# A change to a kernel

A Trainium2 kernel in Tile for eight cores. Each change is traced through the code before it is run; then its result is given, and at the end why.

## The inputs

From the reference program:

~~~python
kernel_name = 'mk_seq_preln_d2_jaxref_r4_d866c9'
~~~

The reference program's inputs, by name, type and shape, before any split over the cores:

~~~text
L0_attn_x: bfloat16 [16, 512, 256]
L0_attn_w_qkv: bfloat16 [256, 768]
L0_attn_b_qkv: bfloat16 [768]
L0_attn_w_out: bfloat16 [256, 256]
L0_attn_b_out: bfloat16 [256]
L0_ffn_U1: bfloat16 [256, 64]
L0_ffn_V1: bfloat16 [64, 1024]
L0_ffn_b1: bfloat16 [1024]
L0_ffn_U2: bfloat16 [1024, 64]
L0_ffn_V2: bfloat16 [64, 256]
L0_ffn_b2: bfloat16 [256]
L1_attn_Wqkv: bfloat16 [16, 48]
L1_attn_bqkv: bfloat16 [48]
L1_attn_Wr: bfloat16 [256, 256]
L1_attn_br: bfloat16 [256]
L1_ffn_w_up: bfloat16 [1024, 256]
L1_ffn_w_down: bfloat16 [256, 1024]
~~~

## The kernel

This version passes the check below. Parts that the changes do not touch are left out, as marked.

~~~python
import numpy as np
from concourse import mybir
from concourse.kernels.custom_comms.operand import get_peer_info
from concourse.libnrt import ArmIdentity
F32 = mybir.dt.float32
BF = mybir.dt.bfloat16
ACT = mybir.ActivationFunctionType
ALU = mybir.AluOpType
AX = mybir.AxisListType
# ... lines 10 to 19 stand in the diff
    def load(self):
        nc, ins, cp = self.nc, self.ins, self.cp
        sp, ac = nc.sync, nc.scalar
        self.x = cp.tile([128, 8, 256], BF, name="x_in")
        xs = ins["L0_attn_x"]
        def ldx(s, h, eng):
            eng.dma_start(
# ... lines 27 to 29 left out
        def mat(key, rows, n, eng):
            t = cp.tile([128, rows // 128, n], BF, name="m_" + key)
            eng.dma_start(out=t[:], in_=ins[key][:, :].rearrange("(k p) n -> p k n", p=128))
# ... lines 33 to 38 left out
        self.idf = cp.tile([128, 128], F32, name="idf")
        self.ident = cp.tile([128, 128], BF, name="ident")
        ldx(0, 0, sp)
        ac.dma_start(out=self.idf[:], in_=ident[:, :])
        ldx(0, 1, sp)
        self.wqkv = mat("L0_attn_w_qkv", 256, 768, ac)
        self.bqkv = row("L0_attn_b_qkv", 768, ac)
        self.bq0 = self.wk.tile([128, 768], BF, name="bq0", bufs=1)
        ac.dma_start(out=self.bq0[:], in_=ins["L0_attn_b_qkv"][:].partition_broadcast(128))
# ... lines 48 to 50 left out
        self.wdT = cp.tile([128, 8, 256], BF, name="wdT")
        sp.dma_start_transpose(out=self.wuT[:], in_=ins["L1_ffn_w_up"][:, :])
        sp.dma_start_transpose(out=self.wdT[:], in_=ins["L1_ffn_w_down"][:, :])
        self.mhalf = cp.tile([128, 4], F32, name="mhalf")
        nc.gpsimd.memset(self.mhalf[:], -0.5)
        self.phalf = cp.tile([128, 4], F32, name="phalf")
        nc.gpsimd.memset(self.phalf[:], 0.5)
        self.ones1 = cp.tile([1, 512], BF, name="ones1")
        nc.gpsimd.memset(self.ones1[:], 1.0)
        self.QK = {s: cp.tile([128, 4, 2, 16, 32], BF, name=f"QK{s}") for s in range(2)}
# ... lines 61 to 72 left out
        self.V = {}
        for l in range(2):
            for s in range(2):
                self.V[l, s] = cp.tile([128, 4, 16, 17], BF, name=f"V{l}{s}")
        self.QT = {s: cp.tile([128, 4, 2, 512], BF, name=f"QT{s}") for s in range(2)}
        self.AT = {s: cp.tile([128, 4, 256], BF, name=f"AT{s}") for s in range(2)}
        xt = {s: cp.tile([128, 4, 256], F32, name=f"X{s}") for s in range(2)}
        self.X = {(k, s): xt[s] for k in range(3) for s in range(2)}
        self.xnT = {s: cp.tile([128, 2, 512], BF, name=f"xnT{s}") for s in range(2)}
# ... lines 82 to 84 left out
        self.H = {s: self.QK[s][:].rearrange("p a b c d -> p (a b c d)").rearrange("p (f n) -> p f n", f=8) for s in range(2)}
# ... lines 86 to 92 left out
    def load2(self):
        nc, ins, cp = self.nc, self.ins, self.cp
        sp = nc.sync
# ... lines 96 to 109 left out
        self.wo = mat("L0_attn_w_out", 256, 256)
        self.bo = row("L0_attn_b_out", 256)
        self.U1 = mat("L0_ffn_U1", 256, 64)
        self.V1 = cp.tile([65, 1024], BF, name="V1")
        sp.dma_start(out=self.V1[0:64, :], in_=ins["L0_ffn_V1"][:, :])
        sp.dma_start(out=self.V1[64:65, :], in_=ins["L0_ffn_b1"][:].rearrange("(o n) -> o n", o=1))
        self.U2 = mat("L0_ffn_U2", 1024, 64)
        self.V2 = cp.tile([65, 256], BF, name="V2")
        sp.dma_start(out=self.V2[0:64, :], in_=ins["L0_ffn_V2"][:, :])
        sp.dma_start(out=self.V2[64:65, :], in_=ins["L0_ffn_b2"][:].rearrange("(o n) -> o n", o=1))
        W = ins["L1_attn_Wqkv"]
# ... lines 121 to 123 left out
        for qk in range(2):
# ... lines 125 to 147 left out
        self.bv = cp.tile([128, 16], BF, name="bv")
        sp.dma_start(out=self.bv[:], in_=bq[32:48].partition_broadcast(128))
        self.Wr = mat("L1_attn_Wr", 256, 256)
        self.br = row("L1_attn_br", 256)
# ... lines 152 to 154 left out
    def tern_sum(self):
        nc = self.nc
        self.tsum = self.cp.tile([128, 2], F32, name="tsum")
        for i, w in enumerate((self.wuT, self.wdT)):
            nc.scalar.activation(
                self.y[:].rearrange("p a b -> p (a b)"), w[:].rearrange("p a b -> p (a b)"), ACT.Abs,
                accum_out=self.tsum[:, i:i + 1],
            )
    def tern(self):
        nc, cp = self.nc, self.cp
        ps = self.ps.tile([128, 512], F32, name="mm", tag="mm")
        nc.tensor.matmul(ps[:, 0:2], lhsT=self.onesf[:], rhs=self.tsum[:], start=True, stop=True)
        thr = cp.tile([128, 2], F32, name="thr")
        nthr = cp.tile([128, 2], F32, name="nthr")
        nc.vector.tensor_scalar(thr[:], ps[:, 0:2], 0.5 / (1024 * 256), None, op0=ALU.mult)
        nc.vector.tensor_scalar(nthr[:], ps[:, 0:2], -0.5 / (1024 * 256), None, op0=ALU.mult)
        neg = self.y[:].rearrange("p a b -> p (a b)")
        for i, w in enumerate((self.wuT, self.wdT)):
            wf = w[:].rearrange("p a b -> p (a b)")
            nc.vector.tensor_scalar(neg, wf, nthr[:, i:i + 1], None, op0=ALU.is_lt)
            nc.vector.scalar_tensor_tensor(
                out=wf, in0=wf, scalar=thr[:, i:i + 1], in1=neg, op0=ALU.is_gt, op1=ALU.subtract
            )
    def ln(self, src, s, extra=None, act=False, its=(0, 4)):
        nc, wk = self.nc, self.wk
        a, b = its
        n = b - a
# ... lines 182 to 208 stand in the diff
                    )
                else:
                    (nc.gpsimd if i2 else nc.vector).tensor_scalar(
                        xn[:, it, :], src(it), rs[:, k:k + 1], nb[:, k:k + 1], op0=ALU.mult, op1=ALU.add
                    )
# ... lines 214 to 285 stand in the diff
                    nc.tensor.transpose(
# ... lines 287 to 296 stand in the diff
        (384, ((3, 3, 1), (2, 2, 2))),
    )
    BASE = (0, 384, 896, 1280)
    OFF = {
        (1, 1): 0, (0, 0): 128, (0, 1): 256, (0, 2): 384, (0, 3): 512, (1, 2): 640, (1, 3): 768,
        (3, 3): 896, (2, 2): 1024, (2, 3): 1152,
    }
    CS = ((0,), (1, 2))
    def sc_mm(self, t, s, g, hh, c, rows):
        QT, r0 = self.QT[s], 32 * hh
        off = 0
        for jb, q0, nq in self.CH[c][1]:
            w = 128 * nq
            self.nc.tensor.matmul(
                t[:, off:off + w],
                lhsT=QT[r0:r0 + rows, g, 1, 128 * jb:128 * jb + 128],
                rhs=QT[r0:r0 + rows, g, 0, 128 * q0:128 * q0 + w],
                start=off == 0, stop=True, skip_group_check=True,
            )
            off += w
    def newP(self, l, s, g):
        self.P[l, s, g] = self.pp.tile([128, 4, 1280], BF, name="P", tag="P")
    def den(self, s, g, c):
        nc = self.nc
# ... lines 321 to 342 stand in the diff
            v = P[:, 0:3, a:b]
# ... lines 344 to 353 stand in the diff
        v = P[:, :, o:o + 256]
        nc.gpsimd.affine_select(
            out=v, in_=v, pattern=[[0, 8], [1, 128]], compare_op=ALU.is_gt if strict else ALU.is_ge,
            fill=1.0 if strict else 0.0, base=0, channel_multiplier=-1,
# ... lines 358 to 363 stand in the diff
        if l == 1:
            for i in range(2):
                it = 2 * half + i
                for jb in range(it + 1, 4):
                    nc.tensor.matmul(
                        O[:, i, :, :].rearrange("p h d -> p (h d)"), lhsT=self.onesP[:],
                        rhs=V[:, jb, 4 * g:4 * g + 4, :].rearrange("p h d -> p (h d)"),
                        start=first, stop=True, skip_group_check=True,
                    )
                    first = False
        for hh in range(4):
            h = 4 * g + hh
            P = self.P[l, s, g][:, hh, :]
            for i in range(2):
                it = 2 * half + i
                for jb in range(it + 1):
                    o = self.OFF[jb, it]
                    nc.tensor.matmul(
                        O[:, i, hh, :], lhsT=P[:, o:o + 128], rhs=V[:, jb, h, :],
# ... lines 383 to 393 stand in the diff
        nc.vector.reciprocal(rl[:, 0:n, :], O[:, :, :, 16])
        nc.vector.tensor_tensor(
            self.AT[s][:, a:a + n, 64 * g:64 * g + 64].rearrange("p t (h d) -> p t h d", d=16), O[:, :, :, 0:16],
            rl[:, 0:n, :].unsqueeze(3).to_broadcast([128, n, 4, 16]), op=ALU.mult,
        )
# ... lines 399 to 412 stand in the diff
                    nc.tensor.transpose(
                        pt[:, kt, i2, :], self.AT[s][:, 2 * half + i2, 128 * kt:128 * kt + 128], self.ident[:]
                    )
# ... lines 416 to 421 stand in the diff
                for kt in range(2):
                    nc.tensor.matmul(
                        p[:, i2, :], lhsT=self.atT[s][:, kt, 128 * it:128 * it + 128], rhs=w[:, kt, :],
                        start=kt == 0 and i2 == 0, stop=False, skip_group_check=True,
                    )
                nc.tensor.matmul(
                    p[:, i2, :], lhsT=self.ones1[:, 0:128], rhs=b[:], start=False, stop=True, skip_group_check=True
                )
            nc.vector.tensor_tensor(
# ... lines 431 to 446 stand in the diff
            nc.scalar.activation(H[:, f0:f0 + k, c:c + n], p[:].rearrange("p (k n) -> p k n", n=n), act)
# ... lines 448 to 455 stand in the diff
                p[0:64, 0:n], lhsT=self.U1[:, kt, :], rhs=self.xnT[s][:, kt, c:c + n], start=kt == 0, stop=kt == 1
            )
        nc.vector.tensor_copy(self.PT[s][0:64, c:c + n], p[0:64, 0:n])
        H = self.H[s]
        def mm(dst, f, c, n, st):
            nc.tensor.matmul(
# ... lines 462 to 468 stand in the diff
                p[0:64, 0:n], lhsT=self.U2[:, f, :], rhs=H[:, f, c:c + n], start=f == 0, stop=f == 7
# ... lines 470 to 475 stand in the diff
                nc.tensor.matmul(
                    p[:, i2, :], lhsT=self.QTT[s][:, 128 * it:128 * it + 128], rhs=self.V2[:],
                    start=i2 == 0, stop=True, skip_group_check=True,
                )
            nc.vector.tensor_tensor(
                self.X[1, s][:, 2 * half:2 * half + 2, :], p[:], X[:, 2 * half:2 * half + 2, :], op=ALU.add
            )
    def qkv1(self, s, its=(0, 4)):
# ... lines 484 to 499 stand in the diff
                    p[:, 128 * kt:128 * kt + 128], lhsT=self.xnT[s][:, kt, 128 * it:128 * it + 128], rhs=self.bdv[:],
                    start=kt == 0, stop=True, skip_group_check=True,
                )
            nc.vector.tensor_tensor(
# ... lines 504 to 534 stand in the diff
                nc.tensor.matmul(
# ... lines 536 to 561 stand in the diff
        for g in range(4):
            O = self.op.tile([128, 4, 4, 17], F32, name="O", tag="O")
            first = True
            for it in range(4):
                w = 128 * (it + 1)
                nk = w if l == 0 else 512
                for hh in range(4):
                    r0 = 32 * hh
                    t = self.sp.tile([128, 512], F32, name="sc", tag="dd", bufs=3)
                    nc.tensor.matmul(
                        t[:, 0:w], lhsT=QT[r0:r0 + 16, g, 0, 128 * it:w], rhs=QT[r0:r0 + 16, g, 1, 0:w],
# ... lines 573 to 576 left out
                        t2 = self.sp.tile([128, 512], F32, name="sc", tag="den", bufs=2)
# ... lines 578 to 598 left out
                    P = sl.tile([128, 512], BF, name="Pb", tag="Pb")
                    nc.scalar.activation(P[:, 0:nk], S[:, 0:nk], ACT.Exp, scale=0.25, bias=nm[:])
                    pt = self.ps.tile([128, 4, 128], BF, name="tp", tag="mm")
                    for jb in range(nk // 128):
                        nc.tensor.transpose(pt[:, jb, :], P[:, 128 * jb:128 * jb + 128], self.ident[:])
                    PT = sl.tile([128, 4, 128], BF, name="PTs", tag="PTs")
                    nc.vector.tensor_copy(PT[:, 0:nk // 128, :], pt[:, 0:nk // 128, :])
                    for jb in range(nk // 128):
                        nc.tensor.matmul(
                            O[:, it, hh, :], lhsT=PT[:, jb, :], rhs=V[:, jb, 4 * g + hh, :],
                            start=first, stop=True, skip_group_check=True,
                        )
                        first = False
            self.norm(O, s, g, 0, 4)
    def redo(self):
# ... lines 614 to 627 stand in the diff
        nc.vector.tensor_reduce(out=okm[:], in_=self.ok[:].rearrange("p a b -> p (a b)"), axis=AX.X, op=ALU.min)
        ps = self.ps.tile([128, 512], F32, name="mm", tag="mm")
        nc.tensor.matmul(ps[0:1, 0:1], lhsT=okm[:], rhs=self.onesf[:, 0:1], start=True, stop=True)
        self.fl = self.cp.tile([1, 16], F32, name="fl")
        nc.vector.tensor_copy(self.fl[:], ps[0:1, 0:1].to_broadcast([1, 16]))
# ... lines 633 to 638 left out
    def send(self, cc, sem, s, its):
        nc, tc = self.nc, self.tc
        a, b = its
        stage = self.stage[s, a]
        engines = [mybir.EngineType.Pool, mybir.EngineType.SP]
        arms = {}
        for k in range(128):
            arm = ArmIdentity(k, n=128)
            arms[arm.logical] = arm
        for arm in tc.SwitchCoreId(engines, n=128):
            rank = arm.logical % 8
            root = arms[arm.logical - rank]
            mine = self.y[:, 4 * s + a:4 * s + b, :]
            if rank:
                peer = get_peer_info(arm.pa, root.pa)
                cc.remote_dma(
                    stage[rank, :, :], mine.rearrange("p t d -> p (t d)"), remote_sem=sem, pid=peer.peer_pid,
                    routing_id=peer.peer_routing_id, dma_engine_mask=peer.peer_dma_mask,
                )
            else:
                inc = 0
                for r in range(1, 8):
                    inc += bin(get_peer_info(arms[arm.logical + r].pa, root.pa).peer_dma_mask).count("1")
                nc.sync.dma_start(out=self.rows(0, s, a, b), in_=mine)
                cc.wait_inc(sem, inc, acquire=[stage[:, :, :]])
                for r in range(1, 8):
                    nc.sync.dma_start(
                        out=self.rows(r, s, a, b), in_=stage[r, :, :].rearrange("p (t d) -> p t d", d=256)
                    )
    def rows(self, r, s, a, b):
        return self.out[2 * r + s, 128 * a:128 * b, :].rearrange("(t p) d -> p t d", p=128)
    def flags(self, cc, sem):
        nc, wk = self.nc, self.wk
        self.flag()
        cc.remote_dma_broadcast_einops(self.fls[:], self.fl[:], remote_sem=sem, repeat="R p f -> S p R f")
        cc.wait_inc(sem, 16, acquire=[self.fls[:]])
        fm = wk.tile([1, 1], F32, name="fm", bufs=1)
        nc.vector.tensor_reduce(out=fm[:], in_=self.fls[:].rearrange("p a b -> p (a b)"), axis=AX.X, op=ALU.min)
        self.fi = self.cp.tile([1, 1], mybir.dt.int32, name="fi")
        nc.vector.tensor_copy(self.fi[:], fm[:])
    def again(self, rv):
        nc, tc = self.nc, self.tc
        with tc.If(rv < TRIG), tc.sbuf_pool(name="ev", bufs=1) as ev:
            with tc.sbuf_pool(name="sl", bufs=2) as self.sl:
                self.redo()
            every = ev.tile([128, 8, 2048], BF, name="every")
            mine = self.y[:].rearrange("p t d -> p (t d)")
            with tc.collective(replica_groups=[list(range(8))], shared_outs=[every[:]], sems=1) as cc:
                (recv,) = cc.sems
# ... lines 688 to 762 stand in the diff
        with (
            tc.sbuf_pool(name="cp", bufs=1) as self.cp,
            tc.sbuf_pool(name="wk", bufs=2) as self.wk,
            tc.psum_pool(name="ps", bufs=2) as self.ps,
            tc.psum_pool(name="sp", bufs=2) as self.sp,
            tc.psum_pool(name="op", bufs=1) as self.op,
# ... lines 769 to 775 stand in the diff
    K(tc, ins, outs).run()
~~~

## The check

Each version is built for the chip and then run in the instruction-level simulator with its race detector on. The run must end, and the outputs must be finite and agree with the reference within bounds. A version can fail by a data race, a semaphore race, a deadlock, NaN or inf, wrong values, a read of memory that it has not written, or a refusal by the build. The simulator fills memory that was never written with NaN and refuses most reads of bytes that still belong to an earlier tile. Tile gives a tile its slot at its first write; tiles of one tag take their slots in the order in which the code first writes them, while other ready work may be reordered; a deadlock over slots is found when the kernel is built.

## Change 1, to the kernel above

~~~diff
--- before.py
+++ after.py
@@ -10,10 +10,111 @@
 SEQ = ("core_a", "core_b", "hbm")
 def input_shard_spec():
     return {"L0_attn_x": (SEQ, None, None)}
+SWITCH = 4.0
 SHIFT = 87.0
 SMAX = 174.0
 TRIG = 128
+MANUAL = {mybir.EngineType.Activation, mybir.EngineType.PE, mybir.EngineType.DVE}
 LIMIT = float(np.exp(SMAX - SHIFT - 0.5))
+class Weave:
+    def __init__(self):
+        self.clk = {}
+        self.done = {}
+        self.table = None
+        self.held = {}
+        self.cap = {"O": 1, "mm": 1, "dd": 2}
+    def blocked(self, r):
+        if r[0] == "lock":
+            return self.held.get(r[1], 0) >= self.cap[r[1]]
+        return r[1] not in self.done
+    def run(self, *streams):
+        live = []
+        def start(gen, serial, t):
+            st = [gen, serial, t, None]
+            if advance(st):
+                live.append(st)
+        def advance(st):
+            while True:
+                try:
+                    r = next(st[0])
+                except StopIteration:
+                    return False
+                if isinstance(r, list):
+                    st[3] = r
+                    return True
+                if r[0] in ("need", "lock"):
+                    if self.blocked(r):
+                        st[3] = r
+                        return True
+                    grant(st, r)
+                elif r[0] == "unlock":
+                    self.held[r[1]] -= 1
+                    self.done["free", r[1]] = st[2]
+                elif r[0] == "done":
+                    self.done[r[1]] = self.last if not st[1] else st[2]
+                else:
+                    start(r[1], r[2], self.last if not st[1] else st[2])
+        def grant(st, r):
+            if r[0] == "lock":
+                self.held[r[1]] = self.held.get(r[1], 0) + 1
+                if self.cap[r[1]] == 1:
+                    st[2] = max(st[2], self.done.get(("free", r[1]), 0.0))
+            else:
+                st[2] = max(st[2], self.done[r[1]] + r[2])
+        def plan(st):
+            t = st[2]
+            clk = {}
+            pen = 0
+            for e, c in st[3]:
+                eng = e[0]
+                if eng == "A" and len(e) > 1 and self.table not in (None, e):
+                    c += 1.28
+                    pen = SWITCH
+                b = max(t, clk.get(eng, self.clk.get(eng, 0.0)))
+                t = clk[eng] = b + c
+            return b + pen, t, clk
+        self.last = 0.0
+        for gen, serial in streams:
+            start(gen, serial, 0.0)
+        while live:
+            best = None
+            for st in live:
+                if isinstance(st[3], tuple):
+                    if self.blocked(st[3]):
+                        continue
+                    grant(st, st[3])
+                    st[3] = None
+                    if not advance(st):
+                        live.remove(st)
+                        best = True
+                        break
+                    if isinstance(st[3], tuple):
+                        best = True
+                        break
+                b, t, clk = plan(st)
+                if best is None or b < best[0] - 1e-9:
+                    best = (b, t, clk, st)
+            if best is True:
+                continue
+            assert best, [x[3] for x in live]
+            b, t, clk, st = best
+            self.clk.update(clk)
+            for e, c in st[3]:
+                if e[0] == "A" and len(e) > 1:
+                    self.table = e
+            self.last = t
+            if st[1]:
+                st[2] = t + 0.12
+            if not advance(st):
+                live.remove(st)
+def drain(gen):
+    for r in gen:
+        if isinstance(r, tuple) and r[0] == "spawn":
+            drain(r[1])
+def ac(n, k=1, psum=True):
+    return k * (0.055 if psum else 0.095) + n * 0.000833
+def dv(n, k=1, rate=1):
+    return k * 0.067 + n / 960 / rate
 class K:
     def __init__(self, tc, ins, outs):
         self.tc, self.nc, self.ins, self.out = tc, tc.nc, ins, outs[0]
@@ -182,27 +283,36 @@
         mv = wk.tile([128, 4, 2], F32, name="mv", tag="mv", bufs=4)
         st = wk.tile([128, 4, 6], F32, name="st", tag="st", bufs=4)
         for it in range(a, b):
+            yield [("V", 0.34)]
             nc.vector.bn_stats(st[:, it - a, :], src(it))
+        yield [("V", 0.08 * n)]
         for it in range(a, b):
             nc.vector.bn_aggr(mv[:, it - a, :], st[:, it - a, :])
         rs = wk.tile([128, 4], F32, name="rs", tag="rs", bufs=4)
         if act:
+            yield [("Ars", 0.1)]
             nc.scalar.activation(rs[:, 0:n], mv[:, 0:n, 1], ACT.Abs_reciprocal_sqrt, bias=self.eps[:, 0:1])
         else:
+            yield [("P", 0.4 + n * 0.24 * (1 if extra is None else 2))]
             nc.gpsimd.tensor_scalar(rs[:, 0:n], mv[:, 0:n, 1], 1e-5, None, op0=ALU.add)
             nc.gpsimd.tensor_tensor(rs[:, 0:n], rs[:, 0:n], self.mhalf[:, 0:n], op=ALU.pow)
-        if extra is not None:
-            rs = extra(mv, rs, n)
+            if extra is not None:
+                a_ = self.rms(mv, rs, n)
+                yield [("V", 0.6)]
+                rs = extra(a_, rs, n)
         nb = wk.tile([128, 4], F32, name="nb", tag="nb", bufs=4)
+        yield [("V", 0.08)]
         nc.vector.scalar_tensor_tensor(
             out=nb[:, 0:n], in0=mv[:, 0:n, 0], scalar=-1.0, in1=rs[:, 0:n], op0=ALU.mult, op1=ALU.mult
         )
         xn = wk.tile([128, 4, 256], BF, name="xn", tag="xn", bufs=2)
         for half in range(n // 2):
+            yield ("lock", "mm")
             pt = self.ps.tile([128, 2, 2, 128], BF, name="tp", tag="mm")
             for i2 in range(2):
                 k = 2 * half + i2
                 it = a + k
+                yield [("A", 0.3) if i2 and act else ("P", 0.55) if i2 else ("V", 0.3), ("T", 0.25)]
                 if i2 and act:
                     nc.scalar.activation(
                         xn[:, it, :], src(it), ACT.Identity, scale=rs[:, k:k + 1], bias=nb[:, k:k + 1]
@@ -214,72 +324,82 @@
                 for kt in range(2):
                     nc.tensor.transpose(pt[:, kt, i2, :], xn[:, it, 128 * kt:128 * kt + 128], self.ident[:])
             c = 128 * a + 256 * half
+            yield [("V", 0.4)]
             nc.vector.tensor_copy(self.xnT[s][:, :, c:c + 256], pt[:].rearrange("p k i c -> p k (i c)"))
-    def qkv0(self, s, first=False):
-        self.qkv0_ln(s, first)
-        for it in range(4):
-            self.qkv0_mm(s, it)
-        self.qkv0_fin(s)
-    def qkv0_ln(self, s, first=False):
+            yield ("unlock", "mm")
+    def rms(self, mv, rs, n):
+        nc = self.nc
+        a = self.wk.tile([128, 4], F32, name="ra", tag="ra", bufs=2)
+        nc.gpsimd.tensor_tensor(a[:, 0:n], mv[:, 0:n, 1], self.phalf[:, 0:n], op=ALU.pow)
+        nc.gpsimd.tensor_tensor(a[:, 0:n], a[:, 0:n], rs[:, 0:n], op=ALU.mult)
+        return a
+    def qkv0(self, s, fast=False):
         nc, wk = self.nc, self.wk
-        self.fast = fast = s == 0 and first
         if fast:
             nc.gpsimd.tensor_scalar(
                 self.bq0[:, 256:512], self.bq0[:, 256:512], -2.0, 0.0, op0=ALU.mult, op1=ALU.add
             )
-        self.ln(lambda it: self.x[:, 4 * s + it, :], s, act=fast)
-        self.nrm = wk.tile([128, 4, 32], F32, name="nrm", tag="nrm", bufs=2)
-    def qkv0_mm(self, s, it):
-        nc, wk = self.nc, self.wk
-        QK, V, nrm, fast = self.QK[s], self.V[0, s], self.nrm, self.fast
-        for c, (o, n) in enumerate(((0, 512), (512, 256))):
-            p = self.ps.tile([128, 512], F32, name="mm", tag="mm")
-            for kt in range(2):
-                nc.tensor.matmul(
-                    p[:, 0:n], lhsT=self.xnT[s][:, kt, 128 * it:128 * it + 128], rhs=self.wqkv[:, kt, o:o + n],
-                    start=kt == 0, stop=fast and kt == 1,
-                )
-            if not fast:
-                nc.tensor.matmul(
-                    p[:, 0:n], lhsT=self.ones1[:, 0:128], rhs=self.bqkv[:, o:o + n], start=False, stop=True
-                )
-            pv = p[:, 0:n].rearrange("p (h d) -> p h d", d=16)
-            bv = self.bq0[:, o:o + n].rearrange("p (h d) -> p h d", d=16)
-            if c == 0 and fast:
-                nc.vector.tensor_tensor(QK[:, it, 0, :, 0:16], pv[:, 0:16, :], bv[:, 0:16, :], op=ALU.add)
-                nc.vector.scalar_tensor_tensor(
-                    out=QK[:, it, 1, :, 0:16], in0=pv[:, 16:32, :], scalar=-2.0, in1=bv[:, 16:32, :],
-                    op0=ALU.mult, op1=ALU.add,
-                )
-            elif c == 0:
-                nc.vector.tensor_copy(QK[:, it, 0, :, 0:16], pv[:, 0:16, :])
-                nc.scalar.mul(QK[:, it, 1, :, 0:16], pv[:, 16:32, :], -2.0)
-            elif fast:
-                nc.vector.tensor_tensor(V[:, it, :, 0:16], pv[:, 0:16, :], bv[:, 0:16, :], op=ALU.add)
-            else:
-                nc.scalar.copy(V[:, it, :, 0:16], pv[:, 0:16, :])
-        sq = wk.tile([128, 2, 16, 16], F32, name="sq", tag="sq", bufs=2)
-        for qk in range(2):
-            v = QK[:, it, qk, :, 0:16]
-            if fast and qk == 0:
-                nc.scalar.activation(sq[:, qk, :, :], v, ACT.Square)
-            else:
-                nc.gpsimd.tensor_tensor(sq[:, qk, :, :], v, v, op=ALU.mult)
-        nc.vector.tensor_reduce(
-            out=nrm[:, it, :], in_=sq[:].rearrange("p q h d -> p (q h) d"), axis=AX.X, op=ALU.add
-        )
-    def qkv0_fin(self, s):
-        nc, wk = self.nc, self.wk
-        QK, V, nrm, fast = self.QK[s], self.V[0, s], self.nrm, self.fast
+        yield from self.ln(lambda it: self.x[:, 4 * s + it, :], s, act=fast)
+        nrm = wk.tile([128, 4, 32], F32, name="nrm", tag="nrm", bufs=2)
+        QK, V = self.QK[s], self.V[0, s]
+        for it in range(4):
+            for c, (o, n) in enumerate(((0, 512), (512, 256))):
+                yield [("T", n * 0.0018), ("V", 0.35 * (2 - c))] if fast else [
+                    ("T", n * 0.003), *([] if c else [("V", 0.35)]), ("A", 0.27)]
+                p = self.ps.tile([128, 512], F32, name="mm", tag="mm")
+                for kt in range(2):
+                    nc.tensor.matmul(
+                        p[:, 0:n], lhsT=self.xnT[s][:, kt, 128 * it:128 * it + 128], rhs=self.wqkv[:, kt, o:o + n],
+                        start=kt == 0, stop=fast and kt == 1,
+                    )
+                if not fast:
+                    nc.tensor.matmul(
+                        p[:, 0:n], lhsT=self.ones1[:, 0:128], rhs=self.bqkv[:, o:o + n], start=False, stop=True
+                    )
+                pv = p[:, 0:n].rearrange("p (h d) -> p h d", d=16)
+                bv = self.bq0[:, o:o + n].rearrange("p (h d) -> p h d", d=16)
+                if c == 0 and fast:
+                    nc.vector.tensor_tensor(QK[:, it, 0, :, 0:16], pv[:, 0:16, :], bv[:, 0:16, :], op=ALU.add)
+                    nc.vector.scalar_tensor_tensor(
+                        out=QK[:, it, 1, :, 0:16], in0=pv[:, 16:32, :], scalar=-2.0, in1=bv[:, 16:32, :],
+                        op0=ALU.mult, op1=ALU.add,
+                    )
+                elif c == 0:
+                    nc.vector.tensor_copy(QK[:, it, 0, :, 0:16], pv[:, 0:16, :])
+                    nc.scalar.mul(QK[:, it, 1, :, 0:16], pv[:, 16:32, :], -2.0)
+                elif fast:
+                    nc.vector.tensor_tensor(V[:, it, :, 0:16], pv[:, 0:16, :], bv[:, 0:16, :], op=ALU.add)
+                else:
+                    nc.scalar.copy(V[:, it, :, 0:16], pv[:, 0:16, :])
+            sq = wk.tile([128, 2, 16, 16], F32, name="sq", tag="sq", bufs=2)
+            yield [("A", 0.3)] if fast else [("P", 1.3)]
+            for qk in range(2):
+                v = QK[:, it, qk, :, 0:16]
+                if fast and qk == 0:
+                    nc.scalar.activation(sq[:, qk, :, :], v, ACT.Square)
+                else:
+                    nc.gpsimd.tensor_tensor(sq[:, qk, :, :], v, v, op=ALU.mult)
+            yield [("V", 0.6)]
+            nc.vector.tensor_reduce(
+                out=nrm[:, it, :], in_=sq[:].rearrange("p q h d -> p (q h) d"), axis=AX.X, op=ALU.add
+            )
         lo = wk.tile([128, 4, 32], F32, name="lo", tag="lo", bufs=2)
-        for qk, o in ((0, 16), (1, 19)):
-            n_, l_ = nrm[:, :, 16 * qk:16 * qk + 16], lo[:, :, 16 * qk:16 * qk + 16]
-            sl = [QK[:, :, qk, :, o + j] for j in range(3)]
-            nc.vector.tensor_copy(sl[0], n_)
-            nc.vector.tensor_tensor(l_, n_, sl[0], op=ALU.subtract)
-            nc.vector.tensor_copy(sl[1], l_)
-            nc.vector.tensor_tensor(sl[2], l_, sl[1], op=ALU.subtract)
+        yield [("V", 1.2)]
+        for step in range(4):
+            for qk, o in ((0, 16), (1, 19)):
+                n_, l_ = nrm[:, :, 16 * qk:16 * qk + 16], lo[:, :, 16 * qk:16 * qk + 16]
+                sl = [QK[:, :, qk, :, o + j] for j in range(3)]
+                if step == 0:
+                    nc.vector.tensor_copy(sl[0], n_)
+                elif step == 1:
+                    nc.vector.tensor_tensor(l_, n_, sl[0], op=ALU.subtract)
+                elif step == 2:
+                    nc.vector.tensor_copy(sl[1], l_)
+                else:
+                    nc.vector.tensor_tensor(sl[2], l_, sl[1], op=ALU.subtract)
         for g in range(4):
+            alt = fast and g % 2
+            yield [("T", 0.9), ("A", 0.9) if alt else ("V", 0.6)]
             pt = self.ps.tile([128, 2, 512], BF, name="tp", tag="mm")
             for qk in range(2):
                 for it in range(4):
@@ -287,10 +407,11 @@
                         pt[:, qk, 128 * it:128 * it + 128],
                         QK[:, it, qk, 4 * g:4 * g + 4, :].rearrange("p h d -> p (h d)"), self.ident[:],
                     )
-            if fast and g % 2:
+            if alt:
                 nc.scalar.copy(self.QT[s][:, g, :, :], pt[:])
             else:
                 nc.vector.tensor_copy(self.QT[s][:, g, :, :], pt[:])
+            yield ("done", ("QT", s, g))
     CH = (
         (384, ((1, 1, 1), (0, 0, 2))),
         (512, ((0, 2, 2), (1, 2, 2))),
@@ -321,22 +442,27 @@
         P = self.P[0, s, g]
         n = self.CH[c][0]
         for hh in range(4):
+            yield [("T", 0.15), ("Ars", ac(n))]
             t = self.sp.tile([128, 512], F32, name="sc", tag="den", bufs=2)
             self.sc_mm(t, s, g, hh, c, 22)
             nc.scalar.activation(
                 P[:, hh, self.BASE[c]:self.BASE[c + 1]], t[:, 0:n], ACT.Abs_reciprocal_sqrt, bias=self.eps[:, 1:2]
             )
+        yield ("done", ("D", s, g, c))
     def dots(self, s, g, half):
         nc = self.nc
-        P = self.P[0, s, g]
         for c in self.CS[half]:
             n = self.CH[c][0]
+            yield ("need", ("D", s, g, c), 0.2)
+            P = self.P[0, s, g]
             for hh in (3, 0, 1, 2):
+                yield [("T", 0.15), ("V", dv(n))]
                 t = self.sp.tile([128, 512], F32, name="sc", tag="dd", bufs=3)
                 self.sc_mm(t, s, g, hh, c, 16)
                 v = P[:, hh, self.BASE[c]:self.BASE[c + 1]]
                 nc.vector.tensor_tensor(v, t[:, 0:n], v, op=ALU.mult)
         a, b = (0, 384) if half == 0 else (384, 1280)
+        yield [("V", dv(1536, 1, 2) if half == 0 else dv(2688, 1, 2))]
         if half:
             v = P[:, 3, a:b]
             nc.gpsimd.tensor_tensor(v, v, v, op=ALU.mult)
@@ -344,10 +470,14 @@
         else:
             v = P[:, :, a:b]
         nc.vector.tensor_tensor(v, v, v, op=ALU.mult)
+        yield [("V", dv(1536 if half == 0 else 2688, 1, 4))]
         nc.vector.tensor_scalar(v, v, SMAX * 4, None, op0=ALU.min)
+        yield ("done", ("T", s, g, half, 0))
         if half:
             v = P[:, 3, a:b]
+            yield [("V", dv(896, 1, 4))]
             nc.vector.tensor_scalar(v, v, SMAX * 4, None, op0=ALU.min)
+        yield ("done", ("T", s, g, half, 1))
     def diag(self, P, half, strict):
         nc = self.nc
         o = 896 * half
@@ -358,6 +488,12 @@
         )
     def pv(self, l, s, g, half):
         nc, wk = self.nc, self.wk
+        yield [("P", 1.25)]
+        self.diag(self.P[l, s, g], half, l == 1)
+        if l == 1:
+            yield ("need", ("V1", s), 0.2)
+        yield ("lock", "O")
+        yield [("T", 0.4 + 0.6 * half)]
         V = self.V[l, s]
         O = self.op.tile([128, 2, 4, 17], F32, name="O", tag="O")
         first = True
@@ -383,11 +519,14 @@
                         start=first, stop=True, skip_group_check=True,
                     )
                     first = False
+        yield [("V", 0.55)]
         rl = self.norm(O, s, g, 2 * half, 2)
         nc.gpsimd.tensor_scalar(
             self.ok[:, 8 * l + 4 * s + g, 8 * half:8 * half + 8], rl[:, 0:2, :].rearrange("p a b -> p (a b)"),
             1.0 / LIMIT, None, op0=ALU.is_ge,
         )
+        yield ("unlock", "O")
+        yield ("done", ("pv", l, s, g, half))
     def norm(self, O, s, g, a, n):
         nc, wk = self.nc, self.wk
         rl = wk.tile([128, 4, 4], F32, name="rl", tag="rl", bufs=3)
@@ -399,14 +538,17 @@
         return rl
     def ex(self, s, g, half):
         nc = self.nc
-        P = self.P[0, s, g]
-        for v in ((P[:, :, 0:384],) if half == 0 else (P[:, 0:2, 384:1280], P[:, 2:4, 384:1280])):
+        for k in range(1 + half):
+            yield ("need", ("T", s, g, half, k if half else 1), 0.15)
+            P = self.P[0, s, g]
+            v = P[:, 2 * k:2 * k + 2, 384:1280] if half else P[:, :, 0:384]
+            yield [("Aexp", ac(1536 if half == 0 else 1792, 1, False))]
             nc.scalar.activation(v, v, ACT.Exp, scale=0.25, bias=self.shift[:])
-        self.diag(P, half, False)
-        self.pv(0, s, g, half)
+        yield ("spawn", self.pv(0, s, g, half), True)
     def oproj(self, s, w, b, src, dst, halves=(0, 1)):
         nc = self.nc
         for half in halves:
+            yield [("T", 0.45), ("V", 0.4)]
             pt = self.ps.tile([128, 2, 2, 128], BF, name="tp", tag="mm")
             for i2 in range(2):
                 for kt in range(2):
@@ -416,6 +558,7 @@
             nc.vector.tensor_copy(
                 self.atT[s][:, :, 256 * half:256 * half + 256], pt[:].rearrange("p k i c -> p k (i c)")
             )
+            yield [("T", 1.5), ("V", 0.6)]
             p = self.ps.tile([128, 2, 256], F32, name="mm", tag="mm")
             for i2 in range(2):
                 it = 2 * half + i2
@@ -431,16 +574,17 @@
                 dst[:, 2 * half:2 * half + 2, :], p[:], src[:, 2 * half:2 * half + 2, :], op=ALU.add
             )
     def oproj0(self, s, halves=(0, 1)):
-        self.oproj(s, self.wo, self.bo, self.x[:, 4 * s:4 * s + 4, :], self.X[0, s], halves)
+        return self.oproj(s, self.wo, self.bo, self.x[:, 4 * s:4 * s + 4, :], self.X[0, s], halves)
     def oproj1(self, s, halves=(0, 1)):
-        self.oproj(s, self.Wr, self.br, self.X[1, s], self.X[2, s], halves)
-    def up(self, s, its, mm, act):
+        return self.oproj(s, self.Wr, self.br, self.X[1, s], self.X[2, s], halves)
+    def up(self, s, its, mm, act, tab):
         nc = self.nc
         H = self.H[s]
         n = 128 * (its[1] - its[0])
         c = 128 * its[0]
         k = 512 // n
         for f0 in range(0, 8, k):
+            yield [("T", 0.45), (tab, ac(512))]
             p = self.ps.tile([128, 512], F32, name="mm", tag="mm")
             for i in range(k):
                 mm(p[:, n * i:n * i + n], f0 + i, c, n, i == 0)
@@ -448,8 +592,9 @@
     def ffn0(self, s, its=(0, 4)):
         nc = self.nc
         X = self.X[0, s]
-        self.ln(lambda it: X[:, it, :], s, its=its)
+        yield from self.ln(lambda it: X[:, it, :], s, its=its)
         n, c = 128 * (its[1] - its[0]), 128 * its[0]
+        yield [("T", 0.9 * n / 512), ("V", dv(n))]
         p = self.ps.tile([128, 512], F32, name="mm", tag="mm")
         for kt in range(2):
             nc.tensor.matmul(
@@ -462,7 +607,8 @@
                 dst, lhsT=self.V1[:, 128 * f:128 * f + 128], rhs=self.PT[s][:, c:c + n], start=st, stop=True,
                 skip_group_check=True,
             )
-        self.up(s, its, mm, ACT.Gelu_apprx_tanh)
+        yield from self.up(s, its, mm, ACT.Gelu_apprx_tanh, "Ag0")
+        yield [("T", 2.0 * n / 512), ("V", dv(n))]
         p = self.ps.tile([128, 512], F32, name="mm", tag="mm")
         for f in range(8):
             nc.tensor.matmul(
@@ -470,6 +616,7 @@
             )
         nc.vector.tensor_copy(self.QTT[s][0:64, c:c + n], p[0:64, 0:n])
         for half in range(its[0] // 2, its[1] // 2):
+            yield [("T", 0.6), ("V", 0.6)]
             p = self.ps.tile([128, 2, 256], F32, name="mm", tag="mm")
             for i2 in range(2):
                 it = 2 * half + i2
@@ -484,16 +631,19 @@
         nc = self.nc
         X = self.X[1, s]
         n, c = 128 * (its[1] - its[0]), 128 * its[0]
-        self.ln(lambda it: X[:, it, :], s, its=its)
+        yield from self.ln(lambda it: X[:, it, :], s, its=its)
         for g in range(4):
             for qk in range(2):
+                yield [("T", 0.3), ("V", dv(n))]
                 p = self.ps.tile([128, 512], F32, name="mm", tag="mm")
                 nc.tensor.matmul(
                     p[:, 0:n], lhsT=self.bd[qk, g % 2][:], rhs=self.xnT[s][:, g // 2, c:c + n], start=True, stop=True
                 )
                 nc.vector.tensor_scalar(self.QT[s][:, g, qk, c:c + n], p[:, 0:n], self.bb[qk][:], None, op0=ALU.add)
+            yield ("done", ("QT1", s, g, its[1]))
         V = self.V[1, s]
         for it in range(*its):
+            yield [("T", 0.25), ("V", 0.35)]
             p = self.ps.tile([128, 512], F32, name="mm", tag="mm")
             for kt in range(2):
                 nc.tensor.matmul(
@@ -504,31 +654,28 @@
                 V[:, it, :, 0:16], p[:, 0:256].rearrange("p (h d) -> p h d", d=16),
                 self.bv[:].unsqueeze(1).to_broadcast([128, 16, 16]), op=ALU.add,
             )
+        if its[1] == 4:
+            yield ("done", ("V1", s))
     def sc1(self, s, g, c):
         nc = self.nc
         P = self.P[1, s, g]
         n = self.CH[c][0]
         for hh in range(4):
+            yield [("T", 0.15), ("Aexp", ac(n))]
             k = self.k1 = (self.k1 + 1) % 5
             tag = ("dd", "den")[k % 2]
             t = self.sp.tile([128, 512], F32, name="sc", tag=tag, bufs=(3, 2)[k % 2])
             self.sc_mm(t, s, g, hh, c, 16)
             nc.scalar.activation(P[:, hh, self.BASE[c]:self.BASE[c + 1]], t[:, 0:n], ACT.Exp, scale=0.25)
-    def pv1(self, s, g, half):
-        self.diag(self.P[1, s, g], half, True)
-        self.pv(1, s, g, half)
     def ffn1(self, s, its=(0, 4)):
         nc, wk = self.nc, self.wk
         X = self.X[2, s]
-        def extra(mv, rs, n):
-            a = wk.tile([128, 4], F32, name="ra", tag="ra", bufs=2)
-            nc.gpsimd.tensor_tensor(a[:, 0:n], mv[:, 0:n, 1], self.phalf[:, 0:n], op=ALU.pow)
-            nc.gpsimd.tensor_tensor(a[:, 0:n], a[:, 0:n], rs[:, 0:n], op=ALU.mult)
+        def extra(a, rs, n):
             nc.vector.tensor_scalar(a[:, 0:n], a[:, 0:n], 1e-8, None, op0=ALU.add)
             nc.vector.reciprocal(a[:, 0:n], a[:, 0:n])
             nc.vector.tensor_tensor(a[:, 0:n], a[:, 0:n], rs[:, 0:n], op=ALU.mult)
             return a
-        self.ln(lambda it: X[:, it, :], s, extra, its=its)
+        yield from self.ln(lambda it: X[:, it, :], s, extra, its=its)
         H = self.H[s]
         def mm(dst, f, c, n, st):
             for kt in range(2):
@@ -536,26 +683,37 @@
                     dst, lhsT=self.wuT[:, kt, 128 * f:128 * f + 128], rhs=self.xnT[s][:, kt, c:c + n],
                     start=st and kt == 0, stop=kt == 1, skip_group_check=True,
                 )
-        self.up(s, its, mm, ACT.Gelu)
+        yield from self.up(s, its, mm, ACT.Gelu, "Ag1")
         for it in range(*its):
-            p = self.ps.tile([128, 512], F32, name="mm", tag="mm")
-            for f in range(8):
-                hb = H[:, f, 128 * it:128 * it + 128]
-                nc.tensor.matmul(p[:, 0:256], lhsT=hb, rhs=self.wdT[:, f, :], start=f == 0, stop=f == 7,
-                                 skip_group_check=True)
-                nc.tensor.matmul(p[:, 256:384], lhsT=hb, rhs=hb, start=False, stop=f == 7, skip_group_check=True)
-            junk = wk.tile([128, 128], F32, name="junk", tag="junk", bufs=2)
-            ss = wk.tile([128, 1], F32, name="ss", tag="ss", bufs=2)
-            nc.vector.tensor_tensor(junk[:], p[:, 256:384], self.idf[:], op=ALU.mult)
-            nc.vector.tensor_reduce(out=ss[:], in_=junk[:], axis=AX.X, op=ALU.add)
-            r = wk.tile([128, 1], F32, name="rr", tag="rr", bufs=2)
-            nc.vector.tensor_scalar(r[:], ss[:], 1.0 / 1024, None, op0=ALU.mult)
-            nc.gpsimd.tensor_tensor(r[:], r[:], self.phalf[:, 0:1], op=ALU.pow)
-            nc.vector.tensor_scalar(r[:], r[:], 1e-8, None, op0=ALU.add)
-            nc.vector.reciprocal(r[:], r[:])
-            nc.vector.scalar_tensor_tensor(
-                out=self.y[:, 4 * s + it, :], in0=p[:, 0:256], scalar=r[:], in1=X[:, it, :], op0=ALU.mult, op1=ALU.add
-            )
+            yield ("spawn", self.down(s, it), True)
+    def down(self, s, it):
+        nc, wk = self.nc, self.wk
+        X, H = self.X[2, s], self.H[s]
+        yield ("lock", "dd")
+        yield [("T", 1.9)]
+        p = self.sp.tile([128, 512], F32, name="sc", tag="dd", bufs=3)
+        for f in range(8):
+            hb = H[:, f, 128 * it:128 * it + 128]
+            nc.tensor.matmul(p[:, 0:256], lhsT=hb, rhs=self.wdT[:, f, :], start=f == 0, stop=f == 7,
+                             skip_group_check=True)
+            nc.tensor.matmul(p[:, 256:384], lhsT=hb, rhs=hb, start=False, stop=f == 7, skip_group_check=True)
+        junk = wk.tile([128, 128], F32, name="junk", tag="junk", bufs=2)
+        ss = wk.tile([128, 1], F32, name="ss", tag="ss", bufs=2)
+        r = wk.tile([128, 1], F32, name="rr", tag="rr", bufs=2)
+        yield [("V", 0.5)]
+        nc.vector.tensor_tensor(junk[:], p[:, 256:384], self.idf[:], op=ALU.mult)
+        nc.vector.tensor_reduce(out=ss[:], in_=junk[:], axis=AX.X, op=ALU.add)
+        nc.vector.tensor_scalar(r[:], ss[:], 1.0 / 1024, None, op0=ALU.mult)
+        yield [("P", 0.6)]
+        nc.gpsimd.tensor_tensor(r[:], r[:], self.phalf[:, 0:1], op=ALU.pow)
+        yield [("V", 0.5)]
+        nc.vector.tensor_scalar(r[:], r[:], 1e-8, None, op0=ALU.add)
+        nc.vector.reciprocal(r[:], r[:])
+        nc.vector.scalar_tensor_tensor(
+            out=self.y[:, 4 * s + it, :], in0=p[:, 0:256], scalar=r[:], in1=X[:, it, :], op0=ALU.mult, op1=ALU.add
+        )
+        yield ("unlock", "dd")
+        yield ("done", ("y", s, it))
     def attn_max(self, l, s):
         nc, sl = self.nc, self.sl
         QT, V = self.QT[s], self.V[l, s]
@@ -614,14 +772,14 @@
         nc = self.nc
         for s in range(2):
             self.qk_ones(s)
-            self.qkv0(s)
+            drain(self.qkv0(s))
             self.attn_max(0, s)
-            self.oproj0(s)
-            self.ffn0(s)
-            self.qkv1(s)
+            drain(self.oproj0(s))
+            drain(self.ffn0(s))
+            drain(self.qkv1(s))
             self.attn_max(1, s)
-            self.oproj1(s)
-            self.ffn1(s)
+            drain(self.oproj1(s))
+            drain(self.ffn1(s))
     def flag(self):
         nc, wk = self.nc, self.wk
         okm = wk.tile([128, 1], F32, name="okm", bufs=1)
@@ -688,75 +846,89 @@
                 cc.remote_dma_broadcast_einops(every[:], mine, remote_sem=recv, repeat="R p f -> S p R f")
                 cc.wait_inc(recv, 16, acquire=[every[:]])
             self.store(every)
+    def dens(self, s):
+        for g in range(4):
+            yield ("need", ("QT", s, g), 0.2)
+            self.newP(0, s, g)
+            for c in range(3):
+                yield from self.den(s, g, c)
+    def dotss(self, order):
+        for s, g, half in order:
+            yield from self.dots(s, g, half)
+    def exps(self, order):
+        yield ("need", ("D", 1, 3, 2), 0.0)
+        for s, g, half in order:
+            yield from self.ex(s, g, half)
+    def att1(self, s, its, cs):
+        half = its[0] // 2
+        for g in range(4):
+            yield ("need", ("QT1", s, g, its[1]), 0.3)
+            if (1, s, g) not in self.P:
+                self.newP(1, s, g)
+            for c in cs:
+                yield from self.sc1(s, g, c)
+            for h in range(its[0] // 2, its[1] // 2):
+                yield ("spawn", self.pv(1, s, g, h), True)
+    def chain0(self, s, its):
+        halves = range(its[0] // 2, its[1] // 2)
+        for h in halves:
+            for g in range(4):
+                yield ("need", ("pv", 0, s, g, h), 0.2)
+        yield from self.oproj0(s, halves)
+        yield from self.ffn0(s, its)
+        cs = [c for h in halves for c in self.CS[h]]
+        yield ("spawn", self.att1(s, its, cs), False)
+        yield from self.qkv1(s, its)
+    def chain1(self, s, its):
+        halves = range(its[0] // 2, its[1] // 2)
+        for h in halves:
+            for g in range(4):
+                yield ("need", ("pv", 1, s, g, h), 0.2)
+        yield from self.oproj1(s, halves)
+        yield ("need", "tern", 0)
+        yield from self.ffn1(s, its)
+        for it in range(*its):
+            yield ("need", ("y", s, it), 0.1)
+        yield [("P", 0.1)]
+        self.send(self.cc, self.cc.sems[s + its[0] // 2], s, its)
+    def terns(self):
+        yield ("need", ("D", 1, 3, 2), 0.0)
+        yield [("A", 3.6)]
+        self.tern_sum()
+        yield ("need", ("pv", 1, 0, 0, 0), 0.0)
+        yield [("V", 3.0)]
+        self.tern()
+        yield ("done", "tern")
+    def flagss(self):
+        for s in range(2):
+            for g in range(4):
+                for h in range(2):
+                    yield ("need", ("pv", 1, s, g, h), 3.0)
+        yield [("V", 0.4)]
+        self.flags(self.cc, self.cc.sems[3])
     def body(self):
         G = range(4)
-        A, B = (0, 2), (2, 4)
+        A, B, W = (0, 2), (2, 4), (0, 4)
         self.k1 = 0
-        self.qkv0(0, True)
         self.load2()
-        self.qkv0_ln(1)
-        for g in G:
-            self.newP(0, 0, g)
-            for c in range(3):
-                self.den(0, g, c)
-            self.qkv0_mm(1, g)
-        self.qkv0_fin(1)
-        for g in G:
-            self.dots(0, g, 0)
-            self.dots(0, g, 1)
-        for g in G:
-            self.newP(0, 1, g)
-            for c in range(3):
-                self.den(1, g, c)
-        self.tern_sum()
-        for g in G:
-            self.ex(0, g, 0)
-            self.ex(0, g, 1)
-        for g in G:
-            self.dots(1, g, 0)
-        for g in G:
-            self.ex(1, g, 0)
-        self.oproj0(0)
-        self.ffn0(0)
-        for g in G:
-            self.dots(1, g, 1)
-        self.qkv1(0)
-        for g in G:
-            self.ex(1, g, 1)
-        for g in G:
-            self.newP(1, 0, g)
-            for c in range(3):
-                self.sc1(0, g, c)
-            self.pv1(0, g, 0)
-            self.pv1(0, g, 1)
-        self.oproj0(1, (0,))
-        self.ffn0(1, A)
-        self.oproj0(1, (1,))
-        self.ffn0(1, B)
-        self.tern()
         outs = [*(t[:, :, :] for t in self.stage.values()), self.fls[:]]
-        with self.tc.collective(replica_groups=[list(range(8))], shared_outs=outs, sems=4) as cc:
-            self.qkv1(1, A)
-            self.oproj1(0)
-            self.ffn1(0)
-            self.qkv1(1, B)
-            self.send(cc, cc.sems[0], 0, (0, 4))
-            for g in G:
-                self.newP(1, 1, g)
-                self.sc1(1, g, 0)
-            for g in G:
-                self.pv1(1, g, 0)
-            self.oproj1(1, (0,))
-            for g in G:
-                self.sc1(1, g, 1)
-                self.sc1(1, g, 2)
-                self.pv1(1, g, 1)
-            self.flags(cc, cc.sems[3])
-            self.oproj1(1, (1,))
-            self.ffn1(1, A)
-            self.send(cc, cc.sems[1], 1, (0, 2))
-            self.ffn1(1, B)
-            self.send(cc, cc.sems[2], 1, (2, 4))
+        with self.tc.collective(replica_groups=[list(range(8))], shared_outs=outs, sems=4) as self.cc:
+            Weave().run(
+                (self.qkv0(0, True), True),
+                (self.qkv0(1), True),
+                (self.dens(0), False),
+                (self.chain0(1, B), True),
+                (self.chain0(1, A), True),
+                (self.chain0(0, W), True),
+                (self.exps([(0, g, h) for g in G for h in (0, 1)] + [(1, g, 0) for g in G] + [(1, g, 1) for g in G]), False),
+                (self.dens(1), False),
+                (self.dotss([(0, g, h) for g in G for h in (0, 1)] + [(1, g, 0) for g in G] + [(1, g, 1) for g in G]), False),
+                (self.chain1(0, W), True),
+                (self.chain1(1, A), True),
+                (self.chain1(1, B), True),
+                (self.terns(), True),
+                (self.flagss(), True),
+            )
     def run(self):
         tc, nc = self.tc, self.nc
         self.P = {}
@@ -769,7 +941,7 @@
         ):
           with tc.sbuf_pool(name="pp", bufs=9) as self.pp:
             self.load()
-            with tc.manual_schedule(engines={mybir.EngineType.Activation}):
+            with tc.manual_schedule(engines=MANUAL):
                 self.body()
           self.again(nc.values_load(self.fi[0:1, 0:1], min_val=0, max_val=128))
 def kernel(tc, ins, outs):
~~~

### Trace

1. Hunks in order.
- New `SWITCH`, `MANUAL` (Activation, PE, DVE), the emission-time scheduler `Weave`, `drain`, and the cost helpers `ac` and `dv`.
- `ln` becomes a generator; `mv/st/rs/nb/xn` (wk) now live across yields; `pt` (tag `mm`) sits under `lock mm`; `rms` is split out (tag `ra`, bufs 2).
- `qkv0` is merged into one generator; `nrm`, `sq`, `lo` (bufs 2).
- `den/dots/pv/ex` become generators; `P`, `O` (bufs 1, locked), tags `den` and `dd`.
- `oproj/up/ffn0/qkv1/sc1/ffn1` become generators; `pv1` is folded into `pv`; new `down` moves its accumulator from `mm` to `dd` (bufs 3, lock cap 2).
- `redo` drains the generators.
- `body` becomes streams; the collective now wraps all of them; `manual_schedule` covers three engines.

2. `Weave` mechanics. Can the emission loop itself stick or crash? `advance` consumes `done`, `unlock` and `spawn`, and stops at a cost list or at a blocked tuple. A blocked tuple is retested by `if self.blocked(st[3]): continue`. `self.last = 0.0` precedes the first `start`. `best is True` is always set just before a `break`, so `best[0]` is never indexed on a bool. Keys match: `("QT", s, g)`, `("D", s, g, c)`, `("T", s, g, half, k)`, `("pv", l, s, g, h)`, `("QT1", s, g, its[1])`, `("V1", s)`, `("y", s, it)`, `"tern"`. The waits form chains with no loop: QT, D, T, pv 0, chain0, QT1/V1, pv 1, chain1. `exps` and `terns` wait for `D 1 3 2`, which `dens(1)` emits without needing either.

3. PSUM slots with PE, ACT and DVE fixed in emission order. Banks: `mm` 2, `dd` 3, `den` 2, `O` 1, total 8, the whole of PSUM. `ln` holds one `mm` tile across yields, from its first transpose to the copy. Can two `ln` hold both slots while a third user is emitted between them? `yield ("lock", "mm")` with cap 1 keeps one holder. Every other `mm` tile is written and read with no yield inside, so the second slot always has its release emitted earlier. `down` holds at most 2 of 3 `dd`; `dots` and `sc1` use the third atomically. `O` is held only between `lock O` and `unlock O`, after `norm`. In `pv` the `V1` need precedes the lock, so O is not held while waiting for it.

4. SBUF slots. `xn`, bufs 2: its first write is under the `mm` lock. A call with `n == 2` ends inside one lock; a call with `n == 4` keeps `xn` between halves. The `n == 4` overlaps are `qkv0(0)` with `qkv0(1)`, two tiles, or one W with one A or B in the lock, two tiles. Closed. `mv/st/rs/nb`, bufs 4: at most the s0, s1A and s1B chains overlap, three. `sq`, `nrm` and `lo`: two `qkv0`, two slots. `junk/ss/rr`: at most two `down` by the `dd` cap.

5. `ra`, bufs 2: three `ffn1` could hold it (0 W, 1 A, 1 B). A third live one would block DVE, since its `extra` would precede the first's last reads. It is held from `rms` to the end of `ln`, about 7 µs by the model. s0 enters when its own `pv 1` are done; B needs `sc1` of c 1 and 2 and V1, and lies well behind. Three at once is not suggested by the costs, though no lock forbids it.

6. `P`, bufs 9, 16 tiles, no lock. Eight layer-0 tiles come first. chain0(0,W) starts after all `pv 0 0`, freeing four, so five are free for layer 1. All eight layer-1 tiles need three more releases. Suspicion: `att1(1,A)` emits its ACT writes before `exps (1,g,1)`, blocking ACT for ever. chain0(1,A) starts after `pv(0,1,3,0)` and runs `oproj` (3.2), `ln` (4.5), FFN (about 13 with a table switch), `ln` (4.5), then QT: over 25 µs. One `dots(1,g,1)` costs about 6.8 on DVE, so g 0 to 2 take about 20 plus contention. Three P tiles are released by then on the estimate; the margin is modest.

7. QT reuse. `qkv1(1,A)` overwrites `QT[1]` columns 0:256, which `dots(1,g,1)` reads as keys (c 1, jb 0 and 1). Formerly every dots preceded it; now no `need` says so. If `dots(1,3,1)` were emitted after the g 3 write, the result would be wrong values. From the end of `dots(1,3,0)`, the last such matmul comes at about 25 µs plus 10 to 15 of chain work on DVE. `exps` starts only after `D 1 3 2` and has about 18 µs of s0 exps first, so chain A starts some 5 to 10 µs late; its g 3 write then falls near 45. The order looks kept, narrowly.

8. s1 B before A? `sc1` for B (c 1, 2) reads keys of columns 0:256 but needs only `("QT1", 1, g, 4)`; `V1` is likewise set by B alone. chain B needs `pv(0,1,g,1)`, emitted after all four half-0 exps and the long half-1 dots, so A is some 30 µs ahead. Closed by the `exps` order on the same grounds.

9. Other aliasing. `H[s]` is `QK[s]`: the QK transposes precede every chain0. `X` is one tile per s, and A and B take disjoint rows. `y`: `tern_sum` and `tern` scratch it, and `yield ("need", "tern", 0)` precedes `ffn1`, hence every `down`. Tile's tracking orders what is emitted in this order.

10. `ex` and `dots`: k 0 covers heads 0:2 and waits for T 0 (heads 0:3 clamped); k 1 covers 2:4 and waits for T 1. Half 0 waits for T 1, emitted at the end. `diag` runs in `pv` after the exps or `sc1`. The P columns for half 1 (384 to 1280) are c 1 and 2. All written first.

11. Collective. `sems[s + its[0] // 2]` gives 0, 1, 2, and the flags use 3: four distinct. `send` follows the `y` needs of its rows; `flagss` waits for all 16 `pv 1`. `load` and its DMA transposes are traced before the collective, and `load2` as well; Tile serializes transposes against remote sends. Emission is identical on all cores.

12. Operands: `down` accumulates 384 fp32 columns, 1536 bytes, in one bank. Only the first matmul has `start`; the Trainium skill's PSUM page says that clears the bank's bits, so `256:384` overwrites on its first write, as needed. GpSimd touches no PSUM. `redo` drains every generator, and `drain` follows the spawned `down`.

13. Weighing: no certain fault. The riskiest new access is `qkv1(1,A)` writing `QT[1]` against `dots(1,3,1)`, kept only by the modelled costs; next are the P and `ra` slots. The locks on `mm`, `dd` and `O` close the clear deadlocks. The forecast is a pass, with a deadlock or wrong values as the residual.

Verdict before the run: it passes the check (chance of passing: 66 in 100).

### Result

The version passed the check.

## Why change 1 passed

A near version deadlocked:

~~~text
concourse.bass_interp.DeadlockException: Deadlock detected!
Tile O_1400 (needed by I-1401, InstMatmult from kernel.py::498) is waiting for a slot of tag 'O' (without tag= or offset=, a tile's tag is its name) of pool 'op' (bufs=1); all of that tag's slots are held by O_1363.
If the tiles on a line above must be live at the same time, raise bufs= for their tag or give some of them another tag.
Core 0, ins I-1402, InstMatmult from kernel.py::498 deadlocked waiting for instruction I-1401, InstMatmult from kernel.py::498 to start in instruction I-1402
[cut]
~~~

From that version to this one (the hunks that bear on the fault; 5 others are left out):

~~~diff
--- before.py
+++ after.py
@@ -22,4 +22,10 @@
         self.done = {}
         self.table = None
+        self.held = {}
+        self.cap = {"O": 1, "mm": 1, "dd": 2}
+    def blocked(self, r):
+        if r[0] == "lock":
+            return self.held.get(r[1], 0) >= self.cap[r[1]]
+        return r[1] not in self.done
     def run(self, *streams):
         live = []
@@ -37,13 +43,23 @@
                     st[3] = r
                     return True
-                if r[0] == "need":
-                    if r[1] not in self.done:
+                if r[0] in ("need", "lock"):
+                    if self.blocked(r):
                         st[3] = r
                         return True
-                    st[2] = max(st[2], self.done[r[1]] + r[2])
+                    grant(st, r)
+                elif r[0] == "unlock":
+                    self.held[r[1]] -= 1
+                    self.done["free", r[1]] = st[2]
                 elif r[0] == "done":
                     self.done[r[1]] = self.last if not st[1] else st[2]
                 else:
                     start(r[1], r[2], self.last if not st[1] else st[2])
+        def grant(st, r):
+            if r[0] == "lock":
+                self.held[r[1]] = self.held.get(r[1], 0) + 1
+                if self.cap[r[1]] == 1:
+                    st[2] = max(st[2], self.done.get(("free", r[1]), 0.0))
+            else:
+                st[2] = max(st[2], self.done[r[1]] + r[2])
         def plan(st):
             t = st[2]
@@ -65,7 +81,7 @@
             for st in live:
                 if isinstance(st[3], tuple):
-                    if st[3][1] not in self.done:
+                    if self.blocked(st[3]):
                         continue
-                    st[2] = max(st[2], self.done[st[3][1]] + st[3][2])
+                    grant(st, st[3])
                     st[3] = None
                     if not advance(st):
@@ -475,4 +493,5 @@
         if l == 1:
             yield ("need", ("V1", s), 0.2)
+        yield ("lock", "O")
         yield [("T", 0.4 + 0.6 * half)]
         V = self.V[l, s]
@@ -507,4 +526,5 @@
             1.0 / LIMIT, None, op0=ALU.is_ge,
         )
+        yield ("unlock", "O")
         yield ("done", ("pv", l, s, g, half))
     def norm(self, O, s, g, a, n):
~~~

The easiest break is tag `O` of pool `op`, which has `bufs=1`. `MANUAL` now fixes the order of Activation, PE and DVE as `Weave` emits it. `pv` yields between the matmuls that write `O` and `self.norm(O, s, g, 2 * half, 2)`, the DVE read that frees it, so another `pv` stream can be picked in that gap.

The near version had no lock. Its message shows `O_1400` (I-1401, a matmult) waiting for a slot of tag 'O' "held by O_1363", and I-1402 waiting behind it. Likely the DVE work queued ahead of that norm needed a matmul placed after I-1401 on PE; the message does not name that link.

Here `yield ("lock", "O")` with capacity 1, checked in `blocked`, lets no second `O` be written until `yield ("unlock", "O")`, which follows `norm` in emission. So each slot's release is emitted before its next first write. The `V1` need precedes the lock, so no stream holds `O` while waiting for it. The `mm` lock in `ln` and the `dd` cap of 2 in `down` apply the same idea to other tiles held across yields.

The deciding rule, that a fixed order is safe for a slot when the release is emitted before the slot's next first write, comes from the code and the message. The order of `qkv1(1, A)` after `dots(1, 3, 1)` has no `need`; the modelled costs alone give it.

On a chip. No chip run of this version is shown, and a pass in the simulator leaves that open.

The trace in hindsight. Step 3 decided it: the `O`, `mm` and `dd` locks put each release before the next first write, and the near run confirms this for `O`.

Loose in step 5: "about 7 µs by the model" fits only a whole-sequence `ln` with all of the Pool step that covers `rms` counted (about 7.5, uncontended); a half gives about 4.4. The yields after that step give about 5.1 and 3.0.

False in step 6: "FFN (about 13 with a table switch)"; with one switch of 1.28 the yields sum to about 9.2, so the chain takes about 21.4 before QT. The first QT1 comes near 22.9 and the last near 27.4. The "near 45" of step 7 carries the same 13: with 9.2, its chain and its 5 to 10 µs of delay give about 32 to 37 before contention, so it does not show the margin that step 7 claims.

Steps 5 to 8 rest on cost estimates. The pass shows that no order fatal to this run was emitted, in `ra`, `P` or `QT`; it adds no dependency there, and other costs are not run.

To carry over. When a change fixes PE, ACT and DVE order from interleaved generators, check for each tile held across a yield that its last read is emitted before any other stream can first write a tile needing that slot. Where only modelled costs order two streams, check that overwrite separately.
